# A change to a kernel

A Trainium2 kernel in raw Bass. Each change is traced through the code before it is run; then its result is given, and at the end why.

## The inputs

The reference program's inputs, by name, type and shape:

~~~text
L0_attn_x: float32 [8, 256, 128]
L0_attn_W_qkv: float32 [128, 384]
L0_attn_b_qkv: float32 [384]
L0_attn_A_qkv: float32 [128, 8]
L0_attn_B_qkv: float32 [8, 384]
L0_attn_W_proj: float32 [128, 128]
L0_attn_b_proj: float32 [128]
L0_attn_A_proj: float32 [128, 8]
L0_attn_B_proj: float32 [8, 128]
L0_ffn_weight_fp8: float32 [128, 128]
L0_ffn_bias: float32 [128]
L0_ffn_input_scale: float32 [1]
L0_ffn_weight_scale: float32 [1]
L1_attn_W_in: float32 [128, 512]
L1_attn_conv_w: float32 [256, 1, 4]
L1_attn_conv_b: float32 [256]
L1_attn_W_xproj: float32 [256, 33]
L1_attn_w_dt: float32 [256]
L1_attn_b_dt: float32 [256]
L1_attn_A_log: float32 [256, 16]
L1_attn_D_param: float32 [256]
L1_attn_W_out: float32 [256, 128]
L1_ffn_router_w: float32 [8, 128]
L1_ffn_w1: float32 [8, 128, 512]
L1_ffn_b1: float32 [8, 512]
L1_ffn_w2: float32 [8, 512, 128]
L1_ffn_b2: float32 [8, 128]
~~~

## The kernel

This version passes the check below. Parts that the changes do not touch are left out, as marked.

~~~python
from contextlib import ExitStack
import concourse.bass as bass
from concourse import mybir
F32 = mybir.dt.float32
BF16 = mybir.dt.bfloat16
I32 = mybir.dt.int32
U32 = mybir.dt.uint32
ALU = mybir.AluOpType
ACT = mybir.ActivationFunctionType
AX = mybir.AxisListType.X
P = 128
EPS = 1e-5
HEADS, HD = 16, 8
PAIRS = HEADS // 2
T = 512
TT = T // P
SEQ = 256
NB = T // SEQ
FP8_MAX = 448.0
STATES = 16
TAPS = 4
DB = 2
NC = 4
CHUNKS = STATES // NC
STEPS = CHUNKS * DB
# ... lines 26 to 29 left out
KPARTS = (0, 0, 0, 1, 1, 2)
VW = 32
LAG = 2
# ... lines 33 to 40 stand in the diff
        self.eng, self.sem, self.base, self.per, self.n = eng, sem, stage * per, per, 0
    def link(self, ins):
        self.n += 1
        ins.then_inc(self.sem, 1)
        self.eng.wait_ge(self.sem, self.base + self.n)
# ... lines 46 to 52 stand in the diff
    CAP = -(-3 * N // (2 * EXPERTS))
    SLOTS = EXPERTS * CAP
    ST = CAP // P
    assert CAP % P == 0
    with ExitStack() as ctx:
        def sb(name, shape, dt=F32):
            return ctx.enter_context(nc.sbuf_tensor(name, shape, dt))
        def psum(name, shape=(P, 512), dt=F32):
            return ctx.enter_context(nc.psum_tensor(name, list(shape), dt))
# ... lines 62 to 71 stand in the diff
        bq = sb("bq", [8, 384])
        ap_ = sb("ap_", [8, P])
        bp = sb("bp", [8, P])
        rows = sb("rows", [P, 3 * P + 2 * P])
        cols = sb("cols", [P, 2 + DB * (TAPS + 3 + STATES)])
        wf = sb("wf", [P, P])
        scales = sb("scales", [P, 2])
# ... lines 79 to 85 stand in the diff
        bqs = sb("bqs", [P, 1])
        aneg = sb("aneg", [P, DB, STATES])
        key8 = sb("key8", [P, TT, EXPERTS])
# ... lines 89 to 101 left out
        convw = col(DB * TAPS)
        convb, dpar, bdt = col(DB), col(DB), col(DB)
        alog = col(DB * STATES)
# ... lines 105 to 107 left out
        wdt_row = rows[:, 3 * P:5 * P]
        xT = sb("xT", [P, T])
        qparts = sb("qparts", [P, 2, 3, T], BF16)
# ... lines 111 to 118 stand in the diff
        oq = sb("oq", [P, 4, T])
        xtok = sb("xtok", [P, TT, P])
        rden = sb("rden", [P, TT, HEADS])
        otok = sb("otok", [P, TT, P])
        oT = sb("oT", [P, T])
# ... lines 124 to 130 left out
        pre = sb("pre", [P, DB, T])
        qc, qm = pre[:, 0, :], pre[:, 1, :]
        x2T = sb("x2T", [P, T])
        xq = x2T[:]
        xpad = sb("xpad", [P, DB, NB, SEQ + TAPS - 1])
# ... lines 136 to 150 stand in the diff
        u = [sb(f"u{n}", [P, NC, T]) for n in range(3)]
        yg = u[2][:, 0:DB, :]
        x3 = sb("x3", [P, TT, P])
# ... lines 154 to 166 left out
        xeT = [da[1][:, 3, 0:CAP], u[0][:, 0, 0:CAP]]
        hT = [u[0][:, 1, 0:CAP], u[0][:, 2, 0:CAP], u[0][:, 3, 0:CAP], u[1][:, 0, 0:CAP]]
        ye = [u[1][:, 1 + n, 0:CAP].rearrange("p (t c) -> p t c", c=P) for n in range(2)]
# ... lines 170 to 179 stand in the diff
        consts = sem("consts")
        prep_pe, prep_act, prep_dve = sem("prep_pe"), sem("prep_act"), sem("prep_dve")
        xT_in, x_in = sem("xT_in"), sem("x_in")
        qkv_mm = sem("qkv_mm")
        parts_ready = sem("parts_ready")
        vaug_ready = sem("vaug_ready")
        q_read, q_split = sem("q_read"), sem("q_split")
# ... lines 187 to 202 stand in the diff
        h_ready = sem("h_ready")
        scanned = sem("scanned")
        y_mm = sem("y_mm")
# ... lines 206 to 217 left out
        gathered = [sem(f"gathered{g}") for g in range(GROUPS)]
        z_dve = sem("z_dve")
# ... lines 220 to 226 stand in the diff
        def wait_apart(eng, signal, count):
            wait(eng, signal, count)
            eng.sem_inc(passed, 1)
# ... lines 230 to 244 left out
        def subslots(a, f, s_):
            n = max(SLOTS_A if a is not None else 0, SLOTS_F if f is not None else 0, SLOTS_S if s_ is not None else 0)
            return [(k, n) for k in range(n) for n in range(4)]
# ... lines 248 to 254 left out
        def _(sp):
            for dst, src in ((wqkv[:], wqkv_in), (wproj[:], wproj_in),
# ... lines 257 to 260 left out
                             (win[:], win_in), (wx[:], wx_in.rearrange("(b p) n -> p b n", p=P)),
                             (wout[:], wout_in.rearrange("(b p) n -> p b n", p=P)), (rwT[:], rwT_in),
                             ):
                sp.dma_start(dst, src).then_inc(w_in, 16)
# ... lines 265 to 275 stand in the diff
                        sp.dma_start(parts[n][:, m], qparts[:, n, r, :]).then_inc(parts_out, 16)
                wait_apart(sp, parts_out, 16 * 2 * len(QPARTS) * (a + 1))
                wait_apart(sp, pv_mm, 32 * a)
                for n, stack in enumerate((qs, ks)):
                    for i in range(2):
                        sp.dma_start(stack[64 * i:64 * i + STACK],
                                     parts[n].rearrange("(j i) n d t -> i (n d) j t", i=2)[i]
                                     ).then_inc(stack_in, 16)
            def phase(a, f, s_):
                if f is not None:
# ... lines 286 to 301 stand in the diff
                w = e % 2
                if e >= 2:
                    sp.wait_ge(e_pe, turn_count(e - 2))
                    sp.dma_start(xe[w], buf[e * CAP:(e + 1) * CAP, :].rearrange("(t p) c -> p t c", p=P)
                                 ).then_inc(tok_in[w], 16)
                    sp.wait_ge(e_pe, down_count(e - 2))
                    sp.wait_ge(e_dve, e - 1)
                sp.dma_start(w1s[w], w1_in[e]).then_inc(we_in[w], 16)
                sp.dma_start(w2s[w], w2_in[e].rearrange("(f p) d -> p f d", p=P)).then_inc(we_in[w], 16)
                sp.dma_start(b2s[w], b2_in[e].partition_broadcast(P)).then_inc(we_in[w], 16)
                if e == 1:
                    sp.wait_ge(scattered, 16 * TILES)
# ... lines 314 to 316 left out
            for g in range(GROUPS):
                sp.wait_ge(z_dve, g + 1)
                sp.dma_start(out[g * T:(g + 1) * T, :].rearrange("(t p) c -> p t c", p=P),
                             x3all[:, g * TT:(g + 1) * TT, :]).then_inc(out_done, 16)
            sp.wait_ge(out_done, 16 * GROUPS)
        @block.tensor
        def _(pe):
            pe.wait_ge(w_in, 16 * LOADS)
            pe.wait_ge(consts, CONSTS)
            pe.matmul(E[0][:, 0:384], aq[:], bq[:], start=True, stop=True)
            pe.matmul(E[1][:, 0:P], ap_[:], bp[:], start=True, stop=True).then_inc(prep_pe, 1)
            pe.wait_ge(prep_dve, PREP_DVE)
# ... lines 329 to 332 left out
            def attend_pre(a):
                pe.wait_ge(xT_in, 16 * (a + 1))
                wait(pe, exp_done, 32 * a)
                wait(pe, ov_read, 8 * a)
                pe.matmul(E[0][:], wqkv[:, 0:P], xT[:], start=True, stop=True).then_inc(qkv_mm, 1)
                pe.matmul(E[1][:], wqkv[:, P:2 * P], xT[:], start=True, stop=True).then_inc(qkv_mm, 1)
                for t in range(TT):
                    last = pe.matmul(V[:, t * P:(t + 1) * P], xT[:, t * P:(t + 1) * P], wqkv[:, 2 * P:],
                                     start=True, stop=True)
                last.then_inc(qkv_mm, 1)
            def max_head(a, q, n):
# ... lines 344 to 366 stand in the diff
                    last = pe.matmul(E[n % 2][:, t * SEQ:(t + 1) * SEQ],
                                     ks[at, j, b * SEQ + t * P:b * SEQ + (t + 1) * P],
                                     qs[at, j, b * SEQ:(b + 1) * SEQ], start=True, stop=True)
                last.then_inc(qk_mm, 1)
            def value_head(a, q, n):
                b, h = q // 4, 4 * (q % 4) + n
                pe.wait_ge(exp_done, 32 * a + 4 * q + n + 1)
                if n == 0:
                    if q == 0:
                        pe.wait_ge(vaug_ready, a + 1)
                    wait(pe, ov_read, 8 * a + q)
                for kt in range(2):
# ... lines 379 to 405 stand in the diff
                    tt = t // 2
                    if t == 0:
                        wait(pe, ov_read, 8 * (g + 1))
                        wait(pe, f_act, A)
                    else:
                        pe.wait_ge(f_dve, D + tt)
                    turn(GF, oq[:, :, tt * P:(tt + 1) * P]).then_inc(f_pe, 1)
                if t == 8:
                    pe.wait_ge(f_dve, D + 4)
                    turn(GF, otok).then_inc(f_pe, 1)
                if t == 10:
                    pe.wait_ge(f_act, A + 1)
# ... lines 418 to 420 left out
                    last.then_inc(f_pe, 1)
                if t == 16:
                    pe.wait_ge(f_dve, D + 5)
                    turn(GF, x1).then_inc(f_pe, 1)
                if t == 20:
                    pe.wait_ge(f_dve, D + 6)
# ... lines 427 to 429 left out
                    last.then_inc(f_pe, 1)
                if t == 26:
                    pe.wait_ge(f_dve, D + 7)
                    turn(GF, x2n).then_inc(f_pe, 1)
                if t in (28, 30, 32, 34):
                    n = (t - 28) // 2
                    pe.wait_ge(f_act, A + 2 + n)
                    pe.matmul(GF[:], win[:, n * P:(n + 1) * P], x2T[:], start=True, stop=True
                              ).then_inc(f_pe, 1)
# ... lines 439 to 452 stand in the diff
                    last.then_inc(f_pe, 1)
            def phase(a, f, s_):
                for k, n in subslots(a, f, s_):
                    q = k - LAG
                    if a is not None:
                        if k < 8:
                            max_head(a, k, n)
                        if 0 <= q < 8:
                            score_head(a, q, n)
# ... lines 462 to 475 stand in the diff
                if g is not None:
                    pe.wait_ge(b_dve, BDVE * g + 1)
                    for t in range(TT):
                        for db in range(DB):
# ... lines 480 to 488 stand in the diff
                    pe.wait_ge(b_act, BACT * g + 1)
                    for t in range(TT):
# ... lines 491 to 499 stand in the diff
                    pe.matmul(counts, tri[:], oh[:], start=True, stop=False, skip_group_check=True)
                    for v in range(TT - 1):
                        pe.matmul(counts[:, v + 1:], ones[:], oh[:, v:v + 1, :].to_broadcast([P, TT - 1 - v, EXPERTS]),
                                  start=False, stop=(v == TT - 2), skip_group_check=True)
                    for t in range(TT):
                        last = pe.matmul(Y[1][:, 32:40], ones[:], oh[:, t, :], start=(t == 0), stop=(t == TT - 1))
                    last.then_inc(b_pe, 1)
            stages(pe, phase, between)
            def e_turn(e):
# ... lines 509 to 511 left out
                turn((GF, GM)[e % 2], xe[e % 2], ST).then_inc(e_pe, 1)
            pe.wait_ge(b_dve, BDVE * GROUPS)
            e_turn(0)
            for e in range(EXPERTS):
# ... lines 516 to 522 stand in the diff
                              ).then_inc(e_pe, 1)
                if e + 1 < EXPERTS:
# ... lines 525 to 528 left out
                for t in range(ST):
                    for f in range(FB):
                        last = pe.matmul(Y[w][:, t * P:(t + 1) * P], hT[f][:, t * P:(t + 1) * P], w2s[w][:, f, :],
# ... lines 532 to 534 left out
        def _(act):
            act.wait_ge(w_in, 16 * LOADS)
            act.activation(aneg[:].rearrange("p b n -> p (b n)"), alog, ACT.Exp).then_inc(prep_act, 1)
            act.dma_start(b1c[:], b1c_in).then_inc(b1_in, 16)
            act.wait_ge(b1_in, 16)
            act.wait_ge(consts, CONSTS)
            def attend_pre(a, step):
                if step == 0:
                    wait(act, pv_mm, 32 * a)
                    wait(act, parts_out, 16 * 2 * len(QPARTS) * a)
                    act.wait_ge(qkv_mm, 3 * a + 1)
                    act.activation(qf[:, 0, :], E[0][:], ACT.Identity, bias=bqs[:, 0:1], scale=HD ** -0.5
                                   ).then_inc(q_read, 1)
                    act.wait_ge(qkv_mm, 3 * a + 2)
                    act.activation(qf[:, 1, :], E[1][:], ACT.Identity, bias=bkc).then_inc(q_read, 1)
                    act.wait_ge(q_read, 4 * a + 2)
                    act.copy(qparts[:, :, 0, :], qf).then_inc(q_read, 1)
                if step == 1:
                    act.wait_ge(q_split, a + 1)
                    act.copy(qparts[:, :, 1, :], qres).then_inc(q_read, 1)
            def exp_head(a, q, n):
                h = 32 * a + 4 * q + n
                act.wait_ge(qk_mm, h + 1)
                wait(act, pv_mm, h - 3)
                act.activation(probs[:, n].rearrange("p k t -> p (k t)"), E[n % 2][:], ACT.Exp).then_inc(exp_done, 1)
            def read_values(a, q):
                act.wait_ge(pv_mm, 32 * a + 4 * q + 4)
                if q == 0:
# ... lines 563 to 576 stand in the diff
                    act.wait_ge(committed, g + 1)
                if st >= 2 and n == 0:
                    act.wait_ge(scanned, 2 * (8 * g + st - 1))
                last = act.activation(da[st % 2][:, n, :], dlt[:, db, :], ACT.Exp,
                                      scale=aneg[:, db, NC * c + n:NC * c + n + 1])
                if n == NC - 1:
                    last.then_inc(da_ready, 1)
            def front(g, t):
                F = FPE * g
                if t == 9:
                    act.wait_ge(f_pe, F + 5)
                    act.copy(oT[:], GF[:]).then_inc(f_act, 1)
                if t == 27:
                    act.wait_ge(f_pe, F + 9)
                    act.copy(x2T[:], GF[:]).then_inc(f_act, 1)
                if t in (29, 31):
                    db = (t - 29) // 2
                    act.wait_ge(f_pe, F + 10 + db)
                    act.copy(xpad[:, db, :, TAPS - 1:], GF[:].rearrange("p (b t) -> p b t", b=NB)
                             ).then_inc(f_act, 1)
                if t in (33, 35):
                    db = (t - 33) // 2
                    act.wait_ge(f_pe, F + 12 + db)
                    act.copy(szn[:, db, :], GF[:]).then_inc(f_act, 1)
                if t == 36:
                    act.wait_ge(f_act, FACT * g + 6)
# ... lines 603 to 616 stand in the diff
                    q = k - LAG
                    if a is not None:
                        if 0 <= q < 8:
                            exp_head(a, q, n)
# ... lines 621 to 628 stand in the diff
                        front(f, 4 * k + n)
            def between(a, g, f):
# ... lines 631 to 655 stand in the diff
                    act.activation(hT[f], bank[:, 0:CAP], ACT.Gelu, bias=b1c[:, e, f:f + 1]).then_inc(e_act, 1)
        @block.vector
        def _(dve):
            prep = Chain(dve, prep_dve, 0, PREP_DVE)
            dve.wait_ge(w_in, 16 * LOADS)
            dve.wait_ge(consts, CONSTS)
# ... lines 662 to 669 stand in the diff
            prep.link(dve.tensor_copy(key8[:], key8i[:]))
            prep.link(dve.tensor_copy(dump[:], dumpi[:]))
            prep.link(dve.memset(ks[:], 1.0))
            dve.wait_ge(prep_pe, 1)
# ... lines 674 to 679 stand in the diff
            prep.link(dve.memset(vaug[:, :, :, HD:HD + 1], 1.0))
            prep.done()
            def norm_stats(ch, ready):
# ... lines 683 to 686 left out
                wait_apart(dve, ch.sem, ch.base + ch.n)
# ... lines 688 to 690 left out
                dve.tensor_scalar(vpe[:], mv[:, :, 1], EPS, None, ALU.add).then_inc(ready, 1)
            def norm_apply(signal, count, dst):
                dve.wait_ge(signal, count)
# ... lines 694 to 697 left out
            def attend_pre(a, step):
                if step == 0:
                    dve.wait_ge(q_read, 4 * a + 3)
                    dve.tensor_tensor(qres, qf, qparts[:, :, 0, :], ALU.subtract).then_inc(q_split, 1)
                    dve.wait_ge(qkv_mm, 3 * a + 3)
                    dve.tensor_tensor(vaug[:, :, :, 0:HD], V[:].rearrange("p (t h d) -> p t h d", t=TT, d=HD),
                                      bv_row.rearrange("p (h d) -> p h d", d=HD).unsqueeze(1)
                                      .to_broadcast([P, TT, HEADS, HD]), ALU.add).then_inc(vaug_ready, 1)
                if step == 1:
                    dve.wait_ge(q_read, 4 * a + 4)
                    dve.wait_ge(q_split, a + 1)
                    dve.tensor_tensor(qparts[:, :, 2, :], qres, qparts[:, :, 1, :], ALU.subtract
# ... lines 710 to 725 stand in the diff
                    dve.wait_ge(u_ready, 3 * (8 * g + st + 1))
                ub = u[st % 3][:, at, :].rearrange("p n t -> p (n t)")
                dve.tensor_tensor_scan(ub, da[st % 2][:, at, :].rearrange("p n t -> p (n t)"), ub, 0.0,
                                       ALU.mult, ALU.add).then_inc(scanned, 1)
# ... lines 730 to 738 stand in the diff
                if t in (1, 3, 5, 7):
                    tt = t // 2
                    dve.wait_ge(f_pe, F + tt + 1)
                    v = GF[:].rearrange("p (h w) -> p h w", w=VW)
                    ch.link(dve.reciprocal(rden[:, tt, :], v[:, :, HD]))
                    dve.tensor_tensor(otok[:, tt, :].rearrange("p (h d) -> p h d", d=HD), v[:, :, 0:HD],
                                      rden[:, tt, :].unsqueeze(2).to_broadcast([P, HEADS, HD]), ALU.mult
                                      ).then_inc(f_dve, 1)
                if t == 11:
                    dve.wait_ge(f_pe, F + 6)
                    dve.wait_ge(f_pool, FPOOL * g + 1)
                    ch.link(dve.tensor_tensor(flat(res[:]), GF[:], flat(xtok[:]), ALU.add))
                    norm_stats(ch, varf_ready)
                if t == 15:
                    norm_apply(rstdf_ready, 2 * g + 1, x1).then_inc(f_dve, 1)
                if t == 17:
                    dve.wait_ge(f_pe, F + 7)
# ... lines 756 to 760 left out
                if t == 19:
                    ch.link(dve.tensor_tensor(qc, qc, qm, ALU.add))
                    dve.tensor_tensor(xq, qc, qm, ALU.subtract).then_inc(f_dve, 1)
                if t == 21:
                    dve.wait_ge(f_pe, F + 8)
                    dve.wait_ge(f_pool, FPOOL * g + 2)
                    ch.link(dve.tensor_tensor(flat(res[:]), GF[:], flat(xtok[:]), ALU.add))
                    norm_stats(ch, varf_ready)
                if t == 25:
                    norm_apply(rstdf_ready, 2 * g + 2, x2n).then_inc(f_dve, 1)
                if t in (30, 31, 32, 33, 34):
                    for db in range(DB):
# ... lines 773 to 775 left out
                        if k == 0:
                            dve.wait_ge(f_act, A + 3 + db)
                        src = xpad[:, db, :, k:k + SEQ]
                        dst = cacc[:, db, :].rearrange("p (b t) -> p b t", b=NB)
                        w = convw[:, db * TAPS + k:db * TAPS + k + 1]
                        if k == 0:
                            last = dve.tensor_scalar(dst, src, w, convb[:, db:db + 1], ALU.mult, ALU.add)
                        else:
                            last = dve.scalar_tensor_tensor(dst, src, w, dst, ALU.mult, ALU.add)
                    if t < 34:
# ... lines 786 to 809 stand in the diff
            def phase(a, f, s_):
                ch = Chain(dve, c_front, f, CFRONT) if f is not None else None
                for k, n in subslots(a, f, s_):
                    if a is not None and k < 8:
# ... lines 814 to 819 stand in the diff
                        max_rows(a, k)
                if f is not None:
                    ch.done()
            def between(a, g, f):
# ... lines 824 to 832 left out
                dve.wait_ge(y_mm, 8 * (g + 1))
# ... lines 834 to 837 left out
                dve.tensor_tensor(yg, yg, sz[:], ALU.mult).then_inc(b_dve, 1)
# ... lines 839 to 856 left out
                dve.tensor_tensor(lg[:], lg[:], wide(top), ALU.subtract).then_inc(b_dve, 1)
# ... lines 858 to 883 left out
            for e in range(EXPERTS):
# ... lines 885 to 889 left out
                dve.tensor_tensor(ye[w], Y[w][:, 0:CAP].rearrange("p (t c) -> p t c", c=P),
                                  b2s[w].unsqueeze(1).to_broadcast([P, ST, P]), ALU.add).then_inc(e_dve, 1)
            for g in range(GROUPS):
# ... lines 893 to 898 left out
                ch.link(dve.tensor_tensor(got, got, gate[:, g * TT:(g + 1) * TT].unsqueeze(2)
                                          .to_broadcast([P, TT, P]), ALU.mult))
                ch.link(dve.tensor_tensor(res[:], got, mine, ALU.add))
                norm_stats(ch, varb_ready)
                norm_apply(rstdb_ready, GROUPS + g + 1, mine).then_inc(z_dve, 1)
                ch.done()
        @block.gpsimd
# ... lines 906 to 929 stand in the diff
            def increments(g, st, half):
                c, db, at = st // DB, st % DB, slice(2 * half, 2 * half + 2)
# ... lines 932 to 938 stand in the diff
                                   dx[:, db, :].unsqueeze(1).to_broadcast([P, 2, T]), ALU.mult).then_inc(u_ready, 1)
            def forget(g, st):
                wait_apart(pool, da_ready, 8 * g + st + 1)
                pool.memset(da[st % 2][:].rearrange("p n (b t) -> p n b t", b=NB)[:, :, :, 0:1], 0.0
                            ).then_inc(u_ready, 1)
            def fold(g, st):
                pool.wait_ge(h_ready, 2 * (8 * g + st + 1))
                ub = u[st % 3]
                pool.tensor_tensor(ub[:, 0:2, :], ub[:, 0:2, :], ub[:, 2:4, :], ALU.add).then_inc(a_ready, 1)
            def front(g, t):
# ... lines 949 to 954 left out
                if t == 17:
                    pool.wait_ge(f_dve, FDVE * g + 5)
                    pool.tensor_tensor(xtok[:], x1[:], bff_row.unsqueeze(1).to_broadcast([P, TT, P]), ALU.add
# ... lines 958 to 960 left out
            def phase(a, f, s_):
                if s_ is not None:
                    increments(s_, 0, 0)
                    increments(s_, 0, 1)
                    forget(s_, 0)
                for k, n in subslots(a, f, s_):
# ... lines 967 to 973 stand in the diff
                        if n == 3 and k < 7:
                            forget(s_, k + 1)
                if s_ is not None:
                    wait(pool, scattered, 16 * TT * s_)
# ... lines 978 to 1002 left out
def kernel(**inputs):
# ... lines 1004 to 1008 left out
    B, S, C = x.shape
# ... lines 1010 to 1012 left out
    arrays = {
# ... lines 1014 to 1022 left out
        "win": a["L1_attn_W_in"], "wx": a["L1_attn_W_xproj"], "wout": a["L1_attn_W_out"],
        "rwT": a["L1_ffn_router_w"].T, "w1": a["L1_ffn_w1"],
# ... lines 1025 to 1029 left out
    args = [nc.dram_tensor(k, v.shape, F32, kind="ExternalInput").ap() for k, v in arrays.items()]
    N = B * S
    slots = EXPERTS * -(-3 * N // (2 * EXPERTS))
# ... lines 1033 to 1039 stand in the diff
~~~

## The check

Each version is built for the chip and then run in the instruction-level simulator with its race detector on. The run must end, and the outputs must be finite and agree with the reference within bounds. A version can fail by a data race, a semaphore race, a deadlock, NaN or inf, wrong values, a read of memory that it has not written, or a refusal by the build. The simulator fills memory that was never written with NaN and refuses most reads of bytes that still belong to an earlier tile.

## Change 1, to the kernel above

~~~diff
--- before.py
+++ after.py
@@ -33,8 +33,8 @@
 SLOTS_A = 8 + LAG + 1
 SLOTS_F = 11
 SLOTS_S = 9
-CONSTS = 14
-CATT, CFRONT, CCOMMIT, CBACK = 2, 22, 1, 21
+CONSTS = 8
+CATT, CFRONT, CCOMMIT, CBACK = 2, 19, 1, 21
 STACK = len(QPARTS) * HD
 class Chain:
     def __init__(self, eng, sem, stage, per):
@@ -46,7 +46,7 @@
     def done(self):
         assert self.n == self.per, (self.n, self.per)
 def layers(nc, xT_in_d, x_in_d, wqkv_in, aqkvT_in, wproj_in, aprojT_in, rows_in, cols_in, wfp8T_in, scales_in,
-           win_in, wx_in, wout_in, rwT_in, w1_in, b1c_in, w2_in, b2_in, buf, eo, parts, out):
+           win_in, wx_in, wout_in, rwT_in, w1_in, b1c_in, w2_in, b2_in, buf, eo, parts, bcd, out):
     N = x_in_d.shape[0]
     GROUPS = N // T
     TILES = N // P
@@ -62,10 +62,8 @@
         def sem(name):
             return ctx.enter_context(nc.semaphore(name))
         ident = sb("ident", [P, P])
-        identb = sb("identb", [P, P], BF16)
         tri = sb("tri", [P, P], BF16)
         ones = sb("ones", [P, P], BF16)
-        sel = sb("sel", [96, 2 * STATES], BF16)
         wqkv = sb("wqkv", [P, 384])
         wproj = sb("wproj", [P, P])
         aq = sb("aq", [8, P])
@@ -79,7 +77,6 @@
         rscale = sb("rscale", [P, 1])
         win = sb("win", [P, 4 * P])
         wx = sb("wx", [P, DB, 33])
-        wx96 = sb("wx96", [P, DB, 96])
         wd = sb("wd", [P, DB, DB * P])
         wout = sb("wout", [P, DB, P])
         rwT = sb("rwT", [P, EXPERTS])
@@ -111,8 +108,8 @@
         qs = sb("qs", [P, PAIRS, T], BF16)
         ks = sb("ks", [P, PAIRS, T], BF16)
         vaug = sb("vaug", [P, TT, HEADS, VW])
-        mx = sb("mx", [P, 8], BF16)
-        mrow = sb("mrow", [8, P], BF16)
+        mx = [sb(f"mx{n}", [P, 32], BF16) for n in range(2)]
+        mrow = [sb(f"mrow{n}", [P, 32], BF16) for n in range(2)]
         probs = sb("probs", [P, 4, 2, SEQ])
         qf = probs[:, 0:2].rearrange("p a k t -> p a (k t)")
         qres = probs[:, 2:4].rearrange("p a k t -> p a (k t)")
@@ -136,15 +133,12 @@
         cacc = sb("cacc", [P, DB, T])
         xn = sb("xn", [P, DB, T])
         szn = sb("szn", [P, DB, T])
-        bct = sb("bct", [96, T], BF16)
-        bcr = sb("bcr", [96, T])
-        bcn = sb("bcn", [96, T], BF16)
+        bcf = sb("bcf", [2 * STATES, T])
         x2 = sb("x2", [P, TT, P])
         xc = sb("xc", [P, DB, T])
         sz = sb("sz", [P, DB, T])
         dlt = sb("dlt", [P, DB, T])
         dx = sb("dx", [P, DB, T])
-        bcs = sb("bcs", [96, T], BF16)
         brep = [sb(f"brep{n}", [P, NC, T]) for n in range(2)]
         crep = [sb(f"crep{n}", [P, NC, T]) for n in range(2)]
         da = [sb(f"da{n}", [P, NC, T]) for n in range(2)]
@@ -170,10 +164,10 @@
         b1c = sb("b1c", [P, EXPERTS, FB])
         yall = brep[0][:].rearrange("p n t -> p (n t)").rearrange("p (t c) -> p t c", c=P)
         E = [psum("E0"), psum("E1")]
-        M = psum("M")
+        M = [psum("M0"), psum("M1")]
+        GM = M[1]
         V = psum("V")
         GF = psum("GF")
-        GM = psum("GM")
         Y = [psum("Y0"), psum("Y1")]
         w_in = sem("w_in")
         zeroed = sem("zeroed")
@@ -187,16 +181,17 @@
         parts_out = sem("parts_out")
         stack_in = sem("stack_in")
         max_mm, max_read = sem("max_mm"), sem("max_read")
-        maxT_mm, mrow_ready = sem("maxT_mm"), sem("mrow_ready")
+        mrow_ready = sem("mrow_ready")
         mrow_in = sem("mrow_in")
         qk_mm, exp_done, pv_mm = sem("qk_mm"), sem("exp_done"), sem("pv_mm")
         ov_read = sem("ov_read")
         f_pe, f_act, f_dve, f_pool = sem("f_pe"), sem("f_act"), sem("f_dve"), sem("f_pool")
-        FPE, FACT, FDVE, FPOOL = 16, 11, 10, 2
+        FPE, FACT, FDVE, FPOOL = 16, 12, 9, 2
         varf_ready, rstdf_ready = sem("varf_ready"), sem("rstdf_ready")
         varb_ready, rstdb_ready = sem("varb_ready"), sem("rstdb_ready")
         committed = sem("committed")
-        bc_mm, bc_read = sem("bc_mm"), sem("bc_read")
+        bc_out = sem("bc_out")
+        b_in, c_in = sem("b_in"), sem("c_in")
         da_ready = sem("da_ready")
         u_ready = sem("u_ready")
         a_ready = sem("a_ready")
@@ -220,7 +215,7 @@
         out_done = sem("out_done")
         block = ctx.enter_context(nc.Block())
         LOADS = 14
-        PREP_DVE = 21
+        PREP_DVE = 17
         def wait(eng, signal, count):
             if not isinstance(count, int) or count > 0:
                 eng.wait_ge(signal, count)
@@ -265,11 +260,25 @@
             sp.wait_ge(consts, CONSTS)
             for r in range(SLOTS // P):
                 sp.dma_start(buf[r * P:(r + 1) * P, :], zeros[:]).then_inc(zeroed, 16)
+            def load_states(s_, c):
+                for dst, signal, row in ((brep[c % 2], b_in, NC * c), (crep[c % 2], c_in, STATES + NC * c)):
+                    if c >= 2 and signal is b_in:
+                        wait_apart(sp, u_ready, 3 * (8 * s_ + 2 * (c - 1)))
+                    if c >= 2 and signal is c_in:
+                        wait_apart(sp, h_ready, 2 * (8 * s_ + 2 * (c - 1)))
+                    sp.dma_start(dst[:], bcd[bass.ds(s_, 1), row:row + NC, :].rearrange("o n t -> o (n t)")
+                                 .to_broadcast([P, NC * T]).rearrange("p (n t) -> p n t", n=NC)).then_inc(signal, 16)
             def between(a, g, f):
+                if a is not None:
+                    wait_apart(sp, qkv_mm, 3 * a)
+                    sp.dma_start(xT[:], xT_in_d[:, bass.ds(a * T, T)]).then_inc(xT_in, 16)
+                if f is not None:
+                    wait_apart(sp, bc_out, 16 * (f + 1))
+                    wait_apart(sp, h_ready, 2 * 8 * f)
+                    load_states(f, 0)
+                    load_states(f, 1)
                 if a is None:
                     return
-                wait_apart(sp, qkv_mm, 3 * a)
-                sp.dma_start(xT[:], xT_in_d[:, bass.ds(a * T, T)]).then_inc(xT_in, 16)
                 sp.wait_ge(parts_ready, a + 1)
                 for n, order in enumerate((QPARTS, KPARTS)):
                     for m, r in enumerate(order):
@@ -286,16 +295,23 @@
                     wait_apart(sp, committed, f)
                     sp.dma_start(xtok[:], x_in_d[bass.ds(f * T, T), :].rearrange("(t p) c -> p t c", p=P)
                                  ).then_inc(x_in, 16)
-                if a is None:
-                    return
-                for q in range(8):
-                    b, j = q // 4, 2 * (q % 4)
-                    sp.wait_ge(mrow_ready, 8 * a + q + 1)
-                    for i in range(2):
-                        for jj in range(2):
-                            dst = qs[64 * i + STACK:64 * i + STACK + 1, j + jj:j + jj + 1, b * SEQ:(b + 1) * SEQ]
-                            sp.dma_start(dst.rearrange("o j (a t) -> o (j a) t", a=2),
-                                         mrow[4 * i + 2 * jj:4 * i + 2 * jj + 2, :]).then_inc(mrow_in, 16)
+                for k, n in subslots(a, f, s_):
+                    if n == 3 and a is not None and k < 8:
+                        q = k
+                        b, j = q // 4, 2 * (q % 4)
+                        sp.wait_ge(mrow_ready, 8 * a + q + 1)
+                        for i in range(2):
+                            for jj in range(2):
+                                dst = qs[64 * i + STACK:64 * i + STACK + 1, j + jj:j + jj + 1, b * SEQ:(b + 1) * SEQ]
+                                c = 4 * i + 2 * jj
+                                for tile in range(2):
+                                    sp.dma_start(dst[:, 0, tile * P:(tile + 1) * P], mrow[q % 2][c + tile::32, :]
+                                                 ).then_inc(mrow_in, 16)
+                    if n == 3 and s_ is not None and k in (1, 3):
+                        load_states(s_, (k + 3) // 2)
+                if f is not None:
+                    sp.wait_ge(f_act, FACT * f + 8)
+                    sp.dma_start(bcd[bass.ds(f, 1), :, :].rearrange("o n t -> (o n) t"), bcf[:]).then_inc(bc_out, 16)
             stages(sp, phase, between)
             sp.wait_ge(y_mm, 8 * GROUPS)
             for e in range(EXPERTS):
@@ -344,23 +360,18 @@
                 b, j, i = q // 4, 2 * (q % 4) + n // 2, n % 2
                 if q == 0 and n == 0:
                     pe.wait_ge(stack_in, 64 * (a + 1))
-                wait(pe, max_read, 32 * a + 4 * q + n)
-                if n == 0:
-                    wait(pe, mrow_ready, 8 * a + q)
+                wait(pe, max_read, 32 * a + 4 * q + n - 1)
                 at = slice(64 * i, 64 * i + STACK)
                 for t in range(2):
-                    last = pe.matmul(M[:, t * SEQ:(t + 1) * SEQ],
+                    last = pe.matmul(M[n % 2][:, t * SEQ:(t + 1) * SEQ],
                                      qs[at, j, b * SEQ + t * P:b * SEQ + (t + 1) * P],
                                      ks[at, j, b * SEQ:(b + 1) * SEQ], start=True, stop=True)
                 last.then_inc(max_mm, 1)
-            def max_turn(a, q):
-                pe.wait_ge(max_read, 32 * a + 4 * q + 4)
-                pe.transpose(M[0:8, 0:64].bitcast(BF16), mx[:], identb[:]).then_inc(maxT_mm, 1)
             def score_head(a, q, n):
                 b, j, i = q // 4, 2 * (q % 4) + n // 2, n % 2
                 h = 32 * a + 4 * q + n
                 if n == 0:
-                    pe.wait_ge(mrow_in, 64 * (8 * a + q + 1))
+                    pe.wait_ge(mrow_in, 128 * (8 * a + q + 1))
                 wait(pe, exp_done, h - 1)
                 at = slice(64 * i, 64 * i + STACK + 1)
                 for t in range(2):
@@ -379,27 +390,14 @@
                     last = pe.matmul(V[VW * n:VW * (n + 1), 0:SEQ], vaug[:, 2 * b + kt, h, :], probs[:, n, kt, :],
                                      start=(kt == 0), stop=(kt == 1))
                 last.then_inc(pv_mm, 1)
-            def spread(g, c, k, a=None):
-                if c == 0:
-                    if k == 0:
-                        pe.wait_ge(committed, g + 1)
-                        if a is not None:
-                            pe.wait_ge(q_read, 4 * a + 2)
-                    if k >= 2:
-                        pe.wait_ge(bc_read, 32 * g + k - 1)
-                else:
-                    pe.wait_ge(bc_read, 32 * g + 8 * c + k)
-                bank = E[k % 2] if c == 0 else GM
-                row = (k // NC) * STATES + NC * c + k % NC
-                pe.matmul(bank[:], sel[:, row:row + 1].to_broadcast([96, P]), bcs[:], start=True, stop=True
-                          ).then_inc(bc_mm, 1)
-            def states_sum(g, st):
+            def states_sum(g, st, n):
                 c, db = st // DB, st % DB
-                pe.wait_ge(a_ready, 8 * g + st + 1)
-                for n in range(2):
-                    last = pe.matmul(Y[db][:], ident[:], u[st % 3][:, n, :], start=(c == 0 and n == 0),
-                                     stop=(c == CHUNKS - 1 and n == 1), skip_group_check=True)
-                last.then_inc(y_mm, 1)
+                if n == 0:
+                    pe.wait_ge(a_ready, 8 * g + st + 1)
+                last = pe.matmul(Y[db][:], ident[:], u[st % 3][:, n, :], start=(c == 0 and n == 0),
+                                 stop=(c == CHUNKS - 1 and n == 1), skip_group_check=True)
+                if n == 1:
+                    last.then_inc(y_mm, 1)
             def front(g, t):
                 F, A, D = FPE * g, FACT * g, FDVE * g
                 if t in (0, 2, 4, 6):
@@ -439,14 +437,11 @@
                 if t == 37:
                     pe.wait_ge(f_act, A + 7)
                     for eb in range(DB):
-                        last = pe.matmul(GF[0:96, :], wx96[:, eb, :], xn[:, eb, :], start=(eb == 0), stop=(eb == 1))
+                        last = pe.matmul(GF[0:32, :], wx[:, eb, 1:33], xn[:, eb, :], start=(eb == 0), stop=(eb == 1))
                     last.then_inc(f_pe, 1)
                 if t in (39, 41):
                     db = (t - 39) // 2
-                    if db == 0:
-                        pe.wait_ge(f_dve, D + 9)
-                    else:
-                        pe.wait_ge(f_act, A + 8)
+                    pe.wait_ge(f_act, A + 8 + db)
                     for eb in range(DB):
                         last = pe.matmul(GF[:], wd[:, eb, db * P:(db + 1) * P], xn[:, eb, :],
                                          start=(eb == 0), stop=(eb == 1))
@@ -462,14 +457,10 @@
                         if 4 * q + n >= 1 and 4 * q + n <= 32:
                             value_head(a, (4 * q + n - 1) // 4, (n - 1) % 4)
                     if s_ is not None:
-                        if k < 6:
-                            spread(s_, k // 2 + 1, 4 * (k % 2) + n)
-                        if 1 <= k <= 8 and n == 2:
-                            states_sum(s_, k - 1)
+                        if 1 <= k <= 8 and n >= 2:
+                            states_sum(s_, k - 1, n - 2)
                     if f is not None:
                         front(f, 4 * k + n)
-                    if a is not None and n == 3 and k < 8:
-                        max_turn(a, k)
             def between(a, g, f):
                 if a is not None:
                     attend_pre(a)
@@ -480,9 +471,6 @@
                             last = pe.matmul(GM[:, t * P:(t + 1) * P], yg[:, db, t * P:(t + 1) * P], wout[:, db, :],
                                              start=(db == 0), stop=(db == 1))
                     last.then_inc(b_pe, 1)
-                if f is not None:
-                    for k in range(NC):
-                        spread(f, 0, k, a)
                 if g is not None:
                     pe.wait_ge(b_dve, BDVE * g + 2)
                     turn(GM, x3).then_inc(b_pe, 1)
@@ -491,9 +479,6 @@
                         last = pe.matmul(Y[0][:, t * 8:(t + 1) * 8], x3T[:, t * P:(t + 1) * P], rwT[:],
                                          start=True, stop=True)
                     last.then_inc(b_pe, 1)
-                if f is not None:
-                    for k in range(NC, 2 * NC):
-                        spread(f, 0, k)
                 if g is not None:
                     pe.wait_ge(b_dve, BDVE * g + 4)
                     counts = Y[1][:, 0:TT * EXPERTS].rearrange("p (t e) -> p t e", t=TT)
@@ -516,7 +501,7 @@
                 w = e % 2
                 pe.wait_ge(we_in[w], 48 * (e // 2 + 1))
                 pe.wait_ge(e_act, EACT * e + 1)
-                for f, bank in enumerate((E[0], E[1], M, V)):
+                for f, bank in enumerate((E[0], E[1], M[0], V)):
                     if e >= 1:
                         pe.wait_ge(e_act, EACT * (e - 1) + 2 + f)
                     pe.matmul(bank[:, 0:CAP], w1s[w][:, f * P:(f + 1) * P], xeT[w], start=True, stop=True
@@ -563,14 +548,6 @@
                     wait(act, f_pe, FPE * (a - 1) + 4)
                 b = q // 4
                 act.copy(oq[:, q % 4, b * SEQ:(b + 1) * SEQ], V[:, 0:SEQ]).then_inc(ov_read, 1)
-            def read_spread(g, c, k):
-                if c >= 2 and k == 0:
-                    act.wait_ge(u_ready, 3 * (8 * g + 2 * (c - 1)))
-                if c >= 2 and k == NC:
-                    act.wait_ge(h_ready, 2 * (8 * g + 2 * (c - 1)))
-                act.wait_ge(bc_mm, 32 * g + 8 * c + k + 1)
-                bank = E[k % 2] if c == 0 else GM
-                act.copy((brep, crep)[k // NC][c % 2][:, k % NC, :], bank[:]).then_inc(bc_read, 1)
             def decay(g, st, n):
                 c, db = st // DB, st % DB
                 if st == 0 and n == 0:
@@ -603,14 +580,17 @@
                     act.activation(szn[:], szn[:], ACT.Silu)
                     act.wait_ge(f_dve, FDVE * g + 8)
                     act.activation(xn[:], cacc[:], ACT.Silu).then_inc(f_act, 1)
+                if t == 38:
+                    act.wait_ge(f_pe, F + 14)
+                    act.copy(bcf[:], GF[0:32, :]).then_inc(f_act, 1)
                 if t in (40, 42):
                     db = (t - 40) // 2
                     act.wait_ge(f_pe, F + 15 + db)
                     act.activation(pre[:, db, :], GF[:], ACT.Identity, bias=bdt[:, db:db + 1]).then_inc(f_act, 1)
                 if t == 43:
-                    act.wait_ge(f_dve, FDVE * g + 10)
+                    act.wait_ge(f_dve, FDVE * g + 9)
                     act.activation(cacc[:], cacc[:], ACT.Exp).then_inc(f_act, 1)
-                    act.wait_ge(f_act, FACT * g + 10)
+                    act.wait_ge(f_act, FACT * g + 11)
                     act.activation(cacc[:], cacc[:], ACT.Ln, bias=1.0).then_inc(f_act, 1)
             def phase(a, f, s_):
                 for k, n in subslots(a, f, s_):
@@ -621,8 +601,6 @@
                         if 1 <= q <= 8 and n == 1:
                             read_values(a, q - 1)
                     if s_ is not None:
-                        if k < 6:
-                            read_spread(s_, k // 2 + 1, 4 * (k % 2) + n)
                         if k < 7:
                             decay(s_, k + 1, n)
                     if f is not None:
@@ -631,25 +609,21 @@
                 if a is not None:
                     attend_pre(a, 0)
                     attend_pre(a, 1)
-                if f is not None:
-                    for k in range(NC):
-                        read_spread(f, 0, k)
                 if g is not None:
                     act.wait_ge(b_pe, BPE * g + 2)
                     act.copy(x3T[:], GM[:]).then_inc(b_act, 1)
                     act.wait_ge(b_dve, BDVE * g + 3)
                     act.activation(lge[:], lg[:], ACT.Exp).then_inc(b_act, 1)
                 if f is not None:
-                    for k in range(NC, 2 * NC):
-                        read_spread(f, 0, k)
-                        decay(f, 0, k - NC)
+                    for n in range(NC):
+                        decay(f, 0, n)
                 if g is not None:
                     act.copy(x3all[:, bass.ds(g * TT, TT), :], x3[:]).then_inc(b_act, 1)
             stages(act, phase, between)
             for e in range(EXPERTS):
                 act.wait_ge(e_pe, turn_count(e))
                 act.copy(xeT[e % 2], (GF, GM)[e % 2][:, 0:CAP]).then_inc(e_act, 1)
-                for f, bank in enumerate((E[0], E[1], M, V)):
+                for f, bank in enumerate((E[0], E[1], M[0], V)):
                     act.wait_ge(e_pe, up_count(e, f))
                     if e >= 1 and f == 0:
                         act.wait_ge(e_pe, down_count(e - 1))
@@ -662,8 +636,6 @@
             dve.wait_ge(prep_act, 1)
             prep.link(dve.tensor_scalar(aneg[:], aneg[:], -1.0, None, ALU.mult))
             for eb in range(DB):
-                for r in range(3):
-                    prep.link(dve.tensor_copy(wx96[:, eb, 32 * r:32 * (r + 1)], wx[:, eb, 1:33]))
                 prep.link(dve.tensor_scalar(wd[:, eb, :], wdt_row, wx[:, eb, 0:1], None, ALU.mult))
             prep.link(dve.tensor_scalar(wf[:], wf[:], scales[:, 0:1], scales[:, 1:2], ALU.mult, ALU.mult))
             prep.link(dve.reciprocal(rscale[:], scales[:, 0:1]))
@@ -674,6 +646,8 @@
             prep.link(dve.scalar_tensor_tensor(wqkv[:], E[0][:, 0:384], 2.0, wqkv[:], ALU.mult, ALU.add))
             prep.link(dve.scalar_tensor_tensor(wproj[:], E[1][:, 0:P], 2.0, wproj[:], ALU.mult, ALU.add))
             prep.link(dve.memset(carry[:], 0.0))
+            for n in range(2):
+                prep.link(dve.memset(mx[n][:], 0.0))
             prep.link(dve.memset(xpad[:], 0.0))
             prep.link(dve.tensor_scalar(bqs[:], bqc, HD ** -0.5, None, ALU.mult))
             prep.link(dve.memset(vaug[:], 0.0))
@@ -710,16 +684,13 @@
                                       ).then_inc(parts_ready, 1)
             def head_max(a, q, n):
                 dve.wait_ge(max_mm, 32 * a + 4 * q + n + 1)
-                if n == 0:
-                    wait(dve, maxT_mm, 8 * a + q)
                 c = 4 * (n % 2) + 2 * (n // 2)
-                dve.tensor_reduce(mx[:, c:c + 2], M[:].rearrange("p (t k) -> p t k", t=2), AX, ALU.max
-                                  ).then_inc(max_read, 1)
+                dve.tensor_reduce(mx[q % 2][:, c:c + 2], M[n % 2][:].rearrange("p (t k) -> p t k", t=2), AX, ALU.max,
+                                  negate=True).then_inc(max_read, 1)
             def max_rows(a, q):
-                dve.wait_ge(maxT_mm, 8 * a + q + 1)
-                wait(dve, mrow_in, 64 * (8 * a + q))
-                dve.tensor_scalar(mrow[:], M[0:8, 0:64].bitcast(BF16), -1.0, None, ALU.mult
-                                  ).then_inc(mrow_ready, 1)
+                dve.wait_ge(max_read, 32 * a + 4 * q + 4)
+                wait(dve, mrow_in, 128 * (8 * a + q - 1))
+                dve.transpose(mrow[q % 2][:], mx[q % 2][:]).then_inc(mrow_ready, 1)
             def scan_half(g, st, half):
                 at = slice(2 * half, 2 * half + 2)
                 if half == 0:
@@ -730,9 +701,14 @@
             def gate_half(g, st, half):
                 c, at = st // DB, slice(2 * half, 2 * half + 2)
                 dve.wait_ge(scanned, 2 * (8 * g + st) + half + 1)
-                dve.wait_ge(bc_read, 32 * g + 8 * c + 8)
+                if half == 0:
+                    dve.wait_ge(c_in, 16 * (CHUNKS * g + c + 1))
                 dve.tensor_tensor(u[st % 3][:, at, :], u[st % 3][:, at, :], crep[c % 2][:, at, :], ALU.mult
                                   ).then_inc(h_ready, 1)
+            def fold(g, st):
+                dve.wait_ge(h_ready, 2 * (8 * g + st + 1))
+                ub = u[st % 3]
+                dve.tensor_tensor(ub[:, 0:2, :], ub[:, 0:2, :], ub[:, 2:4, :], ALU.add).then_inc(a_ready, 1)
             def front(g, t, ch):
                 F, A, D = FPE * g, FACT * g, FDVE * g
                 flat = lambda a: a.rearrange("p t c -> p (t c)")
@@ -786,24 +762,14 @@
                         ch.link(last)
                     else:
                         last.then_inc(f_dve, 1)
-                if t == 38:
-                    dve.wait_ge(f_pe, F + 14)
-                    ch.link(dve.tensor_copy(bct[:], GF[0:96, :]))
-                    dve.tensor_tensor(bcr[:], GF[0:96, :], bct[:], ALU.subtract).then_inc(f_dve, 1)
-                if t == 40:
-                    dve.wait_ge(f_dve, D + 9)
-                    ch.link(dve.tensor_copy(bcn[:], bcr[:]))
-                    dve.tensor_copy(bcn[0:32, :], bct[0:32, :])
-                    ch.link(dve.tensor_tensor(bcn[64:96, :], bcr[64:96, :], bcn[64:96, :], ALU.subtract))
                 if t == 42:
-                    dve.wait_ge(f_act, A + 9)
+                    dve.wait_ge(f_act, A + 10)
                     dve.scalar_tensor_tensor(cacc[:], pre[:], -1.0, pre[:], ALU.mult, ALU.min).then_inc(f_dve, 1)
             def commit(f):
                 ch = Chain(dve, c_commit, f, CCOMMIT)
                 dve.wait_ge(f_act, FACT * (f + 1))
                 ch.link(dve.scalar_tensor_tensor(dlt[:], pre[:], 0.0, cacc[:], ALU.max, ALU.add))
                 dve.tensor_tensor(dx[:], dlt[:], xn[:], ALU.mult)
-                dve.tensor_copy(bcs[:], bcn[:])
                 dve.tensor_copy(xc[:], xn[:])
                 dve.tensor_copy(sz[:], szn[:]).then_inc(committed, 1)
                 ch.done()
@@ -814,6 +780,8 @@
                         head_max(a, k, n)
                     if s_ is not None and k < 8:
                         (scan_half, gate_half)[n % 2](s_, k, n // 2)
+                    if s_ is not None and a is None and n == 0 and 1 <= k <= 8:
+                        fold(s_, k - 1)
                     if f is not None:
                         front(f, 4 * k + n, ch)
                     if a is not None and n == 3 and k < 8:
@@ -906,24 +874,17 @@
         def _(pool):
             pool.memset(zeros[:], 0.0).then_inc(consts, 1)
             pool.memset(ident[:], 0.0).then_inc(consts, 1)
-            pool.memset(identb[:], 0.0).then_inc(consts, 1)
             pool.memset(ones[:], 1.0).then_inc(consts, 1)
-            pool.memset(sel[:], 0.0).then_inc(consts, 1)
             pool.memset(mhalf[:], -0.5).then_inc(consts, 1)
             pool.iota(key8i[:], pattern=[[0, TT], [-1, EXPERTS]], base=EXPERTS, channel_multiplier=0
                       ).then_inc(consts, 1)
             pool.iota(dumpi[:], pattern=[[P, TT]], base=SLOTS, channel_multiplier=1).then_inc(consts, 1)
-            pool.wait_ge(consts, 8)
-            for m in (ident, identb):
-                pool.affine_select(out=m[:], in_=m[:], compare_op=ALU.not_equal, fill=1.0, base=0,
-                                   pattern=[[-1, P]], channel_multiplier=1).then_inc(consts, 1)
+            pool.wait_ge(consts, 6)
+            pool.affine_select(out=ident[:], in_=ident[:], compare_op=ALU.not_equal, fill=1.0, base=0,
+                               pattern=[[-1, P]], channel_multiplier=1).then_inc(consts, 1)
             pool.affine_select(out=tri[:], in_=ones[:], compare_op=ALU.is_ge, fill=0.0, base=0,
                                pattern=[[1, P]], channel_multiplier=-1).then_inc(consts, 1)
-            for r in range(3):
-                pool.affine_select(out=sel[:], in_=sel[:], compare_op=ALU.not_equal, fill=1.0, base=-32 * r,
-                                   pattern=[[-1, 2 * STATES]], channel_multiplier=1).then_inc(consts, 1)
-                pool.wait_ge(consts, 12 + r)
-            assert CONSTS == 14
+            assert CONSTS == 8
             def power(ready, signal, count):
                 pool.wait_ge(ready, count)
                 pool.tensor_tensor(rstd[:], vpe[:], mhalf[:], ALU.pow).then_inc(signal, 1)
@@ -932,7 +893,7 @@
                 if half == 0:
                     if st == 0:
                         pool.wait_ge(committed, g + 1)
-                    pool.wait_ge(bc_read, 32 * g + 8 * c + 4)
+                    pool.wait_ge(b_in, 16 * (CHUNKS * g + c + 1))
                     if st >= 3:
                         pool.wait_ge(y_mm, 8 * g + st - 2)
                 pool.tensor_tensor(u[st % 3][:, at, :], brep[c % 2][:, at, :],
@@ -967,7 +928,7 @@
                     if f is not None:
                         front(f, 4 * k + n)
                     if s_ is not None:
-                        if n == 0 and 1 <= k <= 8:
+                        if n == 0 and 1 <= k <= 8 and a is not None:
                             fold(s_, k - 1)
                         if n in (1, 2) and k < 7:
                             increments(s_, k + 1, n - 1)
@@ -1033,7 +994,8 @@
     buf = nc.dram_tensor("slots_in", (slots + N, C), F32, kind="Internal").ap()
     eo = nc.dram_tensor("slots_out", (slots, C), F32, kind="Internal").ap()
     parts = [nc.dram_tensor(f"parts{n}", (HEADS, len(QPARTS), HD, T), BF16, kind="Internal").ap() for n in range(2)]
+    bcd = nc.dram_tensor("b_and_c", (N // T, 2 * STATES, T), F32, kind="Internal").ap()
     out = nc.dram_tensor("out_0", (N, C), F32, kind="ExternalOutput").ap()
-    layers(nc, *args, buf, eo, parts, out)
+    layers(nc, *args, buf, eo, parts, bcd, out)
     r = run(nc, [arrays], core_ids=[0])
     return r.results[0]["out_0"].reshape(B, S, C)
~~~

### Trace

1. The hunks, in order.
 - Constants: CONSTS 14 to 8, CFRONT 22 to 19. The signature gains `bcd`.
 - SBUF: `identb`, `sel`, `wx96`, `bct`, `bcr`, `bcn`, `bcs` go; `mx` and `mrow` become pairs of [128, 32] BF16; `bcf` [32, T] F32 comes.
 - PSUM: `M` becomes M0 and M1, with `GM = M[1]`.
 - Semaphores: `maxT_mm`, `bc_mm`, `bc_read` go; `bc_out`, `b_in`, `c_in` come; FACT is 12, FDVE 9, PREP_DVE 17.
 - SP: `load_states`, new waits in `between`, eight mrow DMAs per q, and a store of `bcf` to `bcd`.
 - PE: `max_turn` and `spread` go, `max_head` alternates banks, `states_sum` is split, the t == 37 product is 32 rows.
 - ACT: `read_spread` goes, a `bcf` copy comes at t == 38.
 - DVE: negated max, DVE transpose, `fold` when a is None, front parts removed.
 - Pool: fewer constants, `increments` waits on `b_in`, `fold` only with a.
 - Host: `b_and_c` in DRAM.

2. Counts. Pool memsets zeros, ident, ones and mhalf, then two iotas: 6, which meets `pool.wait_ge(consts, 6)`. Two affine_selects give 8. DVE prep loses 2*3 copies and gains two memsets: 21 - 6 + 2 = 17. CFRONT loses one link at t == 38 and two at t == 40: 19. FDVE loses the t == 38 increment, so t == 42 gives number 9, which ACT awaits at t == 43. The ACT front order is oT 1, x2T 2, xpad 3 and 4, szn 5 and 6, xn 7, bcf 8, pre 9 and 10, Exp 11, Ln 12. `A + 8 + db`, `A + 10` and `+ 11` agree. The counts close.

3. Space and banks. PSUM is E0, E1, M0, M1, V, GF, Y0, Y1: eight banks. SBUF shrinks. For `max_head`, head h writes bank h % 2 and waits for max_read >= h - 1, so head h - 2 has been read. GM is written in `between` after `b_dve, BDVE * g + 1`. DVE had waited `max_read, 32 * a + 4 * q + 4` in `max_rows` before it came to that increment, so M1 was read. ACT's x3T copy from GM is awaited through `b_act, BACT * g + 1`. Bank sharing closes.

4. Max rows. The Trainium skill (VectorE) gives DVE transpose as independent 32x32 blocks, so mrow[32r + c, i] = mx[32r + i, c]. `head_max` writes columns 4i + 2jj and the next, one per tile. The source `mrow[q % 2][c + tile::32, :]` takes four rows of 32 values, tokens 0..127 in order, already negated. Columns 8..31 were set by `dve.memset(mx[n][:], 0.0)`. The destination is 128 elements on one partition; the element counts match. Values close. Whether the builder takes a [1, 128] against [4, 32] pair is not shown by the printed lines.

5. B and C. `wx[:, eb, 1:33]` is what each wx96 third copied. Rows 0..15 are B and 16..31 are C, and `row` is NC*c or STATES + NC*c. Can ACT overwrite `bcf` for group f + 1 while the store for f still reads it? ACT's decay at st = 2 awaits `scanned` of group f. That follows u_ready, then b_in, then SP's wait `bc_out, 16 * (f + 1)`, and t == 38 sits at k = 9. It is ordered.

6. Can SP lock up? At k = 1 it issues the mrow DMAs of q = 1, then waits for u_ready 3*(8s + 2) and h_ready 2*(8s + 2). These need Pool steps 0 and 1 and DVE gates at k = 0 and 1; neither needs mrow q = 2. At k = 3 it waits for gate 3. That needs increments 3, which need y_mm 8g + 1 from PE's k = 1. PE at k = 4 wants mrow q = 2, issued before that point. No cycle appears.

7. mrow_in, now double buffered. Each q makes 2*2*2 = 8 DMAs, 128 counts. `max_rows` waits `mrow_in, 128 * (8 * a + q - 1)`, PE waits `mrow_in, 128 * (8 * a + q + 1)`. Are the counts of one q alone in flight when its wait is tested? Take a = 0.
 - `max_rows(0)` sets mrow_ready to 1; SP issues q = 0, eight DMAs.
 - `max_rows(1)` waits for 128*0, which `wait` skips, and sets mrow_ready to 2.
 - SP waits only for mrow_ready 2 and issues eight more on the same mrow_in.
 - PE at k = 2 runs `score_head(0, 0, 0)`, waiting for 128, with sixteen DMAs able to be in flight.
 Could PE hold back q = 1? `max_head(0, 1, n)` at k = 1 precedes any score head, so it does not.

8. The old code had DVE wait for `64 * (8 * a + q)` before it wrote mrow q, so SP could not issue q before all of q - 1 had landed. That wait is now one q looser. The Trainium skill (DMA) says completion is not FIFO per issuing engine, and that two DMAs in flight on one semaphore can let a threshold pass before the earlier one has landed. So 128 can be reached with q = 1's counts while part of q = 0's row is missing from `qs`. `max_rows(2)`, waiting for 128 before it rewrites mrow[0], has the same weakness. This one does not close.

9. b_in and c_in. `load_states(f, 0)` and `load_states(f, 1)` are issued one after the other in `between`. For c = 0 and c = 1 both B loads add 16 to b_in with no wait between them. Pool's step 0 waits `b_in, 16 * (CHUNKS * g + c + 1)`, which is 16 for g = 0. The load of brep[1] can supply some of those 16 counts while brep[0] is still being written. The c_in wait of `gate_half` at c = 0 is alike. It is the same fault, met at least a stage later. Elsewhere the printed code keeps alternating loads on `tok_in[w]` and `we_in[w]`, one semaphore per slot.

10. The remaining places. `fold` on DVE when a is None waits for h_ready 2*(8g + st + 1), whose gates are earlier on DVE. `states_sum` waits for a_ready at n == 0 and increments at n == 1. brep and crep of the previous group are protected by `h_ready, 2 * 8 * f`. These close.

11. The counts, banks and values hold. What fails is the meaning of two shared DMA counts. The first met is mrow_in in the first attention phase, where score_head's 128 can be met by increments of q = 0 or of q = 1; b_in and c_in follow. The consequence could also show as a data race on `qs` or `brep`, but the ambiguous wait is the root and is met before the read. The forecast is a semaphore race. The remaining doubt is whether the simulator treats DMAs of one queue as ordered.

Verdict before the run: it fails with a semaphore race (chance of passing: 21 in 100).

### Result

The version failed with a semaphore race.

~~~text
SemaphoreRace: PE (I-680) waits for semaphore $118 mrow_in >= 128, which can be met by SP (I-114) (incremented it to 16), SP (I-115) (incremented it to 32), SP (I-116) (incremented it to 48), SP (I-117) (incremented it to 64), SP (I-118) (incremented it to 80), SP (I-119) (incremented it to 96), SP (I-120) (incremented it to 112), SP (I-121) (incremented it to 128) and also by SP (I-117) (incremented it to 64), SP (I-118) (incremented it to 80), SP (I-119) (incremented it to 96), SP (I-120) (incremented it to 112), SP (I-121) (incremented it to 128), SP (I-123) (incremented it to 144), SP (I-124) (incremented it to 160), SP (I-125) (incremented it to 176): on hardware the wait may pass after either.
~~~

## Trying a fix

Steps 7 to 9 found this fault. PE (I-680) wants mrow_in >= 128, one row set of q = 0, yet SP (I-123) to (I-125) of q = 1 can supply counts. A repair must give each slot of mrow, brep and crep its own semaphore, thereby covering b_in and c_in as well.

~~~diff
--- before.py
+++ after.py
@@ -183,5 +183,5 @@
         max_mm, max_read = sem("max_mm"), sem("max_read")
         mrow_ready = sem("mrow_ready")
-        mrow_in = sem("mrow_in")
+        mrow_in = [sem(f"mrow_in{n}") for n in range(2)]
         qk_mm, exp_done, pv_mm = sem("qk_mm"), sem("exp_done"), sem("pv_mm")
         ov_read = sem("ov_read")
@@ -192,5 +192,6 @@
         committed = sem("committed")
         bc_out = sem("bc_out")
-        b_in, c_in = sem("b_in"), sem("c_in")
+        b_in = [sem(f"b_in{n}") for n in range(2)]
+        c_in = [sem(f"c_in{n}") for n in range(2)]
         da_ready = sem("da_ready")
         u_ready = sem("u_ready")
@@ -262,8 +263,9 @@
                 sp.dma_start(buf[r * P:(r + 1) * P, :], zeros[:]).then_inc(zeroed, 16)
             def load_states(s_, c):
-                for dst, signal, row in ((brep[c % 2], b_in, NC * c), (crep[c % 2], c_in, STATES + NC * c)):
-                    if c >= 2 and signal is b_in:
+                for dst, signal, row in ((brep[c % 2], b_in[c % 2], NC * c),
+                                         (crep[c % 2], c_in[c % 2], STATES + NC * c)):
+                    if c >= 2 and signal is b_in[c % 2]:
                         wait_apart(sp, u_ready, 3 * (8 * s_ + 2 * (c - 1)))
-                    if c >= 2 and signal is c_in:
+                    if c >= 2 and signal is c_in[c % 2]:
                         wait_apart(sp, h_ready, 2 * (8 * s_ + 2 * (c - 1)))
                     sp.dma_start(dst[:], bcd[bass.ds(s_, 1), row:row + NC, :].rearrange("o n t -> o (n t)")
@@ -307,5 +309,5 @@
                                 for tile in range(2):
                                     sp.dma_start(dst[:, 0, tile * P:(tile + 1) * P], mrow[q % 2][c + tile::32, :]
-                                                 ).then_inc(mrow_in, 16)
+                                                 ).then_inc(mrow_in[q % 2], 16)
                     if n == 3 and s_ is not None and k in (1, 3):
                         load_states(s_, (k + 3) // 2)
@@ -372,5 +374,5 @@
                 h = 32 * a + 4 * q + n
                 if n == 0:
-                    pe.wait_ge(mrow_in, 128 * (8 * a + q + 1))
+                    pe.wait_ge(mrow_in[q % 2], 128 * (4 * a + q // 2 + 1))
                 wait(pe, exp_done, h - 1)
                 at = slice(64 * i, 64 * i + STACK + 1)
@@ -690,5 +692,5 @@
             def max_rows(a, q):
                 dve.wait_ge(max_read, 32 * a + 4 * q + 4)
-                wait(dve, mrow_in, 128 * (8 * a + q - 1))
+                wait(dve, mrow_in[q % 2], 128 * (4 * a + q // 2))
                 dve.transpose(mrow[q % 2][:], mx[q % 2][:]).then_inc(mrow_ready, 1)
             def scan_half(g, st, half):
@@ -703,5 +705,5 @@
                 dve.wait_ge(scanned, 2 * (8 * g + st) + half + 1)
                 if half == 0:
-                    dve.wait_ge(c_in, 16 * (CHUNKS * g + c + 1))
+                    dve.wait_ge(c_in[c % 2], 16 * (CHUNKS // 2 * g + c // 2 + 1))
                 dve.tensor_tensor(u[st % 3][:, at, :], u[st % 3][:, at, :], crep[c % 2][:, at, :], ALU.mult
                                   ).then_inc(h_ready, 1)
@@ -894,5 +896,5 @@
                     if st == 0:
                         pool.wait_ge(committed, g + 1)
-                    pool.wait_ge(b_in, 16 * (CHUNKS * g + c + 1))
+                    pool.wait_ge(b_in[c % 2], 16 * (CHUNKS // 2 * g + c // 2 + 1))
                     if st >= 3:
                         pool.wait_ge(y_mm, 8 * g + st - 2)
~~~

DVE writes mrow q + 2 only after the 128 counts of q on the same semaphore, so SP's next increments there follow the counted ones. The reload of a brep or crep slot follows u_ready or h_ready from readers that awaited its previous load. Each parity has four q and two chunks per group, which the new counts use. Three more semaphores are needed. A race or wrong value hidden behind the first fault is the main doubt. Chance of passing: 76 in 100.

The patched version passed the check.

The pass confirms that the patch as a whole removes the race on `mrow_in` and that no fault hidden behind it stops the check; the patched version was not run on a chip. The patch cures the fault. The "must" in the text before it is too strict: for `mrow`, a DVE wait for all counts of the round before would also order the rounds, but would give up their overlap. The patch keeps both slots and the overlap of two rounds, at the price of three more semaphores. The `b_in` and `c_in` hunks were not tested alone, so the run does not prove that they were needed.

## Why change 1 failed

The rule comes from the message and from the Trainium skill's DMA page: completion is not FIFO per issuing engine, and counts from two DMAs in flight can let a wait pass early.

Before the change, DVE waited for every earlier `mrow` DMA before its next write. B and C reached `brep` and `crep` by ACT copies, with no DMA count.

A chip could be harmed: by that page the wait can pass with rows of `qs` stale. Not run.

The trace in hindsight. Steps 7 and 8 decided it, and they hold: the loosened `max_rows` wait and sixteen DMAs on one count.

The result settles the doubt of step 11 for this wait: the checker does not treat the increments of SP's `mrow` DMAs, all of one queue, as ordered. The pass of the patched version settles the doubt of step 4, since it keeps the operand `mrow[q % 2][c + tile::32, :]`.

Step 9's second fault, `b_in` and `c_in` shared by the loads for c = 0 and c = 1, was not reported, because the run stopped earlier. The patched version splits both, so no run shows that fault alone.

Step 9's "a stage later" rests on the left-out `stages` helper. Step 11 miscounts: it speaks of two shared DMA counts, but there are three, `mrow_in`, `b_in` and `c_in`.

To carry over. When a DMA buffer is doubled, or its writer's wait is loosened, check whether DMAs that a wait does not count can be in flight on its semaphore together with those that it counts. If so, give each buffer its own semaphore, or order the later DMAs after the wait or after the counted increments.
